# A change to a kernel

A Trainium2 kernel in raw Bass. Each change is traced through the code before it is run; then its result is given, and at the end why.

## The inputs

From the reference program:

~~~python
kernel_name = 'mk_audio_tower_d2_tok_audfeat1024_r4_049f2f'
~~~

The reference program's inputs, by name, type and shape:

~~~text
x: float32 [8, 750, 256]
L0_attn_Wq: float32 [16, 256]
L0_attn_bq: float32 [16]
L0_attn_Wk: float32 [16, 256]
L0_attn_bk: float32 [16]
L0_attn_Wv: float32 [16, 256]
L0_attn_bv: float32 [16]
L0_ffn_w_gate: float32 [704, 256]
L0_ffn_w_up: float32 [704, 256]
L0_ffn_w_down: float32 [256, 704]
L1_attn_attn_circuit_params: float32 [16, 16]
L1_attn_ffn_circuit_params: float32 [16]
L1_attn_w1: float32 [1024, 16]
L1_attn_b1: float32 [1024]
L1_attn_w2: float32 [256, 1024]
L1_attn_b2: float32 [256]
L1_attn_gamma1: float32 [256]
L1_attn_beta1: float32 [256]
L1_attn_gamma2: float32 [256]
L1_attn_beta2: float32 [256]
L1_ffn_Wg: float32 [8, 256]
L1_ffn_routing_bias: float32 [8]
L1_ffn_W1: float32 [8, 682, 256]
L1_ffn_W2: float32 [8, 682, 256]
L1_ffn_W3: float32 [8, 256, 682]
L1_ffn_Ws1: float32 [682, 256]
L1_ffn_Ws2: float32 [682, 256]
L1_ffn_Ws3: float32 [256, 682]
~~~

## The kernel

This version passes the check below. Parts that the changes do not touch are left out, as marked.

~~~python
from contextlib import ExitStack
import concourse.bass as bass
from concourse import mybir
F32 = mybir.dt.float32
F32R = mybir.dt.float32r
I32 = mybir.dt.int32
ALU = mybir.AluOpType
ACT = mybir.ActivationFunctionType
AX = mybir.AxisListType
P = 128
D = 256
KD = D // P
TILES = 24
CT = 4
CHUNKS = TILES // CT
CW = CT * P
TOK = TILES * P
HD = 16
KS = 66
FI = 704
FK = 6
BLK = 16
NF = 1024
FT = NF // P
NJ = TILES // 2
MAXG = 8
QC = 2 * 32 + HD
EXPERTS = 8
TOPK = 4
HID = 682
HK = 6
FULL = (HK - 1) * P
HT = HID - FULL
LOW = P // 2
W12_COLS = 2 * FULL + P + 8
GATE_PARTS = (slice(0, TILES - CT), slice(TILES - CT, TILES))
NORMS = ("x", "y1", "z1", "z2", "y2")
ACT_NORMS = ("y1", "z2")
EPS = 1e-5
W12 = KD * W12_COLS
W3 = HK * D
SLOT = 2 * (W12 + W3)
SCRATCH = 2752
ARENA = TILES * D + 2 * KD * TOK + 2 * SLOT + 2 * HK * CW + W12 + W3 + SCRATCH
ROUND = 1.5 * 2.0 ** 23
TWO_PI_HI = 6.28125
TWO_PI_LO = 0.0019353071795864769
INV_TWO_PI = 0.15915494309189535
HALF_PI = 1.5707963267948966
class Order:
    def __init__(self, eng, sem):
        self.eng, self.sem, self.total, self.base, self.k = eng, sem, 0, 0, 0
    def enter(self, i, per):
        self.base, self.per, self.k = self.total + i * per, per, 0
    def leave(self, rounds):
        assert self.k == self.per, (self.k, self.per)
        self.total += rounds * self.per
        self.base, self.k = self.total, 0
    def step(self, ins, alone=None):
        self.k += 1
        ins.then_inc(self.sem, 1)
        self.eng.wait_ge(self.sem, self.base + self.k)
        if alone is not None:
            self.eng.sem_inc(alone, 1)
    def settle(self):
        self.total += self.k
        self.base, self.k = self.total, 0
def tower(nc, x_rows, x_cols, wqkv, bqkv, w_gu, w_dn, cos_w1, cos_w2, vecs, wg, rbias,
          ident_in, before_in, e_w12, e_w3, out):
    ctx = ExitStack()
    with ctx:
        def sem(name):
            return ctx.enter_context(nc.semaphore(name))
        def sb(name, shape, dt=F32):
            return ctx.enter_context(nc.sbuf_tensor(name, shape, dt))
        ident = sb("ident", [P, P])
        wqkv_sb = sb("wqkv_sb", [P, KD, 3 * HD])
        bqkv_sb = sb("bqkv_sb", [P, 3 * HD])
        vec_sb = sb("vec_sb", [P, 5, D])
        wg_sb = sb("wg_sb", [P, KD, EXPERTS])
        rb_sb = sb("rb_sb", [P, EXPERTS])
        before = sb("before", [P, EXPERTS, EXPERTS])
        neg_half = sb("neg_half", [P, CT])
        norms = {}
        for kind in NORMS:
            norms[kind] = dict(stats=sb(f"stats_{kind}", [P, CT, 6]), mv=sb(f"mv_{kind}", [P, CT, 2]),
                               var_eps=sb(f"var_eps_{kind}", [P, CT]), rstd=sb(f"rstd_{kind}", [P, CT]))
        neg_mean = {kind: sb(f"neg_mean_{kind}", [P, CT]) for kind in ACT_NORMS}
        shift = {kind: sb(f"shift_{kind}", [P, CT]) for kind in ACT_NORMS}
        gates = sb("gates", [P, TILES, EXPERTS])
        weights = sb("weights", [P, TILES, EXPERTS])
        row_top = sb("row_top", [P, TILES])
        half_pi = sb("half_pi", [P, 1])
        to_round = sb("to_round", [P, 2])
        base = -(-nc.sbuf_base // 32) * 32
        sb("arena", [P, ARENA])
        def at(name, word, shape, dt=F32):
            return nc.alloc_sbuf_tensor_at(name, shape, dt, offset=base + 4 * word)
        H0 = 0
        U0 = H0 + TILES * D
        C0 = U0 + 2 * KD * TOK
        R0 = C0 + 2 * SLOT + 2 * HK * CW
        S0 = R0 + W12 + W3
        END = S0 + SCRATCH
        assert END == ARENA
        h = at("h", H0, [P, TILES, D])
        u_hi = at("u_hi", U0, [P, KD, TOK], F32R)
        u_lo = at("u_lo", U0 + KD * TOK, [P, KD, TOK], F32R)
        kT = at("kT", U0, [P, TOK], F32R)
        qT = at("qT", U0 + TOK, [P, TOK], F32R)
        o = C0
        def nxt(name, shape, dt=F32):
            nonlocal o
            n = 1
            for s in shape[1:]:
                n *= s
            t = at(name, o, shape, dt)
            o += -(-n // 8) * 8
            return t
        xT = [nxt(f"xT{i}", [P, KD, CW]) for i in range(2)]
        p_seg = nxt("p_seg", [P, CT, P])
        pT_seg = nxt("pT_seg", [P, CT, P])
        ln1 = nxt("ln1", [P, CT, D])
        ln1T = nxt("ln1T", [P, KD, CW])
        qkv = nxt("qkv", [P, CT, 3 * HD])
        kq_pack = nxt("kq_pack", [P, 2, CT, 3 * HD])
        seg_max = nxt("seg_max", [P, CT])
        seg_sum = nxt("seg_sum", [P, CT])
        seg_rec = nxt("seg_rec", [P, CT])
        v1 = nxt("v1", [P, TILES, HD + 1])
        q_st = nxt("q_st", [P, CW], F32R)
        row_max = nxt("row_max", [P, CT, CHUNKS])
        neg_max = nxt("neg_max", [P, CT])
        neg_max2 = nxt("neg_max2", [P, CT, 2])
        probs = nxt("probs", [P, 2, 2, CW])
        oT = nxt("oT", [P, CW])
        att_rec = nxt("att_rec", [P, CT])
        wq_e = nxt("wq_e", [P, FI])
        wq_t = nxt("wq_t", [P, FI])
        wq_s = nxt("wq_s", [P, 3, 64])
        assert o <= C0 + 2 * SLOT
        raw_ffn = at("raw_ffn", R0, [P, 11 * D + 2 * FI])
        raw_w12 = at("raw_w12", R0, [P, KD, W12_COLS])
        raw_w3 = at("raw_w3", R0 + W12, [P, HK, D])
        o = C0
        wgu = nxt("wgu", [P, KD, 2 * FI])
        wdn = nxt("wdn", [P, FK, D])
        w1p = nxt("w1p", [P, NF], F32R)
        xqT = nxt("xqT", [P, KD, CW])
        hqT = nxt("hqT", [P, FK, P])
        qcT = nxt("qcT", [P, CW], F32R)
        xa = nxt("xa", [P, CT, D])
        assert o <= C0 + SLOT
        o = C0 + 2 * SLOT
        w2s = nxt("w2s", [P, FT, D])
        rT = nxt("rT", [P, FT, 2 * P])
        f_t = [nxt(f"f_t{i}", [P, FI]) for i in range(2)]
        q_s = nxt("q_s", [P, 3, 64])
        qc_pack = nxt("qc_pack", [P, CT, QC])
        ones = nxt("ones", [P, P])
        assert o <= R0, (o, R0)
        o = R0
        t_a = nxt("t_a", [P, CT, D])
        t_b = nxt("t_b", [P, CT, D])
        t_c = nxt("t_c", [P, CT, D])
        x1 = nxt("x1", [P, CT, D])
        assert o <= S0
        o = S0
        xe = nxt("xe", [P, CT, D])
        xc = nxt("xc", [P, CT, D])
        g_t = nxt("g_t", [P, FI])
        assert o <= END
        raw_w1 = at("raw_w1", S0, [P, NF])
        o = C0
        slot = []
        for i in range(2):
            slot.append(dict(
                w12=[nxt(f"w12_{x}{i}", [P, KD, W12_COLS], F32R) for x in ("hi", "lo")],
                w3=nxt(f"w3_{i}", [P, HK, 2, D], F32R)))
        hid = [nxt(f"hid_{x}", [P, HK, CW], F32R) for x in ("hi", "lo")]
        assert o == R0
        raw_shared = (at("raw_shared12", C0 + SLOT + W12, [P, KD, W12_COLS]),
                      at("raw_shared3", C0 + SLOT + 2 * W12, [P, HK, 2, D]))
        o = S0
        act_t = nxt("act_t", [P, 2, CW])
        prod_t = nxt("prod_t", [P, 2, CW])
        gate_rel = nxt("gate_rel", [P, TILES, EXPERTS])
        gate_exp = nxt("gate_exp", [P, TILES, EXPERTS])
        assert o <= END
        o = C0
        beats = nxt("beats", [P, TILES, EXPERTS, EXPERTS])
        ties = nxt("ties", [P, TILES, EXPERTS, EXPERTS])
        assert o <= C0 + KD * 2 * FI + FK * D
        ps = ctx.enter_context(nc.psum_tensor("ps", [P, 8, 512], F32))
        psf = ps[:, :, :].rearrange("p b n -> p (b n)")
        names = """consts_loaded xT0_loaded xT1_loaded rows0_loaded rows1_loaded ffn_loaded w12c_loaded
        raw_loaded stored dve_order act_order stage_done waited neg_half_ready packs_zeroed
        scores_ready negmax_ready probs_ready probsT_ps probsT_ready attn_ready var_ready
        rstd_ready ln_ready lnT_ps lnT_ready qkv_ready packs_ready packsT_ps packsT_ready
        qst_ready max_scores max_free negmax2_ready negT_ps qmax_ready
        st_ready p_ready p_used oT_ready o_ps o_used
        w1p_zeroed wT_ps wT_free w1p_hi w1p_ready xq_ready xqT_ps xqT_ready gu_ready silu_ready gu_used
        hq_ready hqT_ps hqT_ready dn_ready pool_order tc_free turns_ready y1_normed red_ready cos_ready
        qc_ready qcT_ps qcT_ready rel_ps rel_ready w2_ready
        u_ready uT_ps uT_f32 uT_hi gate_ps gate_used gate_rel_ready gate_exp_ready weights_ready
        shared_loaded shared_hi shared_ready w_hi w_split h12_ready silu_done pair_free hid_hi hid_ready acc_ready acc_used""".split()
        names += [f"{what}_{kind}" for kind in NORMS for what in ("var", "rstd")]
        s = {n: sem(n) for n in names}
        block = ctx.enter_context(nc.Block())
        def stage_end(eng, n):
            eng.drain().then_inc(s["stage_done"], 1)
            eng.wait_ge(s["stage_done"], 5 * n)
        def wait_alone(eng, sem, value):
            eng.wait_ge(sem, value)
            eng.sem_inc(s["waited"], 1)
        def mm3(outp, st_hi, st_lo, mv_hi, mv_lo, start, stop):
            nc.tensor.matmul(outp, st_hi, mv_hi, start=start, stop=False)
            nc.tensor.matmul(outp, st_hi, mv_lo, start=False, stop=False)
            return nc.tensor.matmul(outp, st_lo, mv_hi, start=False, stop=stop)
        def segments(eng, scores, step):
            scores(0, 0)
            step(0, 0, True, False, True)
            with eng.Fori(0, CHUNKS // 2 - 1) as k:
                step(2 * k + 1, 1, True, True, True)
                step(2 * k + 2, 0, True, True, True)
            step(CHUNKS - 1, 1, True, True, False)
            step(CHUNKS, 0, False, True, False)
        def attention(eng, step):
            step(0, False, True, True)
            with eng.Fori(1, CHUNKS - 2) as c:
                step(c, True, True, True)
            step(CHUNKS - 2, True, True, False)
            step(CHUNKS - 1, True, False, False)
        def pipeline(eng, step):
            step(0, True, False, False)
            step(1, True, True, False)
            with eng.Fori(2, CHUNKS - 1) as i:
                step(i, True, True, True)
            step(CHUNKS - 1, True, True, True)
            step(CHUNKS, False, True, True)
            step(CHUNKS + 1, False, False, True)
        def x_follows(i, X):
            return X and not (isinstance(i, int) and i == CHUNKS - 1)
        def parts(u, half, c):
            flat3 = lambda t: t[:, :, :].rearrange("p k n -> p (k n)")
            n = W12 // CHUNKS
            w3 = slot[u]["w3"][:, bass.ds(c, 1), half, :].rearrange("p k d -> p (k d)")
            return ((flat3(slot[u]["w12"][half])[:, bass.ds(c * n, n)], flat3(raw_w12)[:, bass.ds(c * n, n)]),
                    (w3, raw_w3[:, bass.ds(c, 1), :].rearrange("p k d -> p (k d)")))
        def each_expert(eng, body):
            body(0, 1, True)
            with eng.Fori(0, EXPERTS // 2 - 1) as i:
                body(2 * i + 1, 0, True)
                body(2 * i + 2, 1, True)
            body(EXPERTS - 1, 0, True)
            body(EXPERTS, 1, False)
        def shared(half):
            return slot[1]["w12"][half][:, :, :], slot[1]["w3"][:, :, half, :]
        def shared_raw():
            return raw_shared[0][:, :, :], raw_shared[1][:, :, 1, :]
        def WT(g):
            if g < 6:
                k, j0 = g // 3, 4 * (g % 3)
                w = min(4, 11 - j0) * P
                return wgu[:, k, j0 * P:j0 * P + w], ps[:, g % 4, 0:w]
            k = 2 * (g - 6)
            return wdn[:, k:k + 2, :], ps[:, g % 4, :].rearrange("p (a n) -> p a n", a=2)
        @block.sync
        def _(sp):
            for dst, src in ((ident, ident_in), (wqkv_sb, wqkv), (bqkv_sb, bqkv), (vec_sb, vecs),
                             (wg_sb, wg), (rb_sb, rbias), (before, before_in)):
                full = tuple(slice(None) for _ in dst.shape)
                sp.dma_start(dst[full], src).then_inc(s["consts_loaded"], 16)
            def load_chunk(c, u):
                sp.dma_start(xT[u][:, :, :], x_cols[bass.ds(c, 1)].rearrange("a p k t -> p (a k) t")).then_inc(s[f"xT{u}_loaded"], 16)
                sp.dma_start(h[:, bass.ds(c * CT, CT), :],
                             x_rows[bass.ds(c, 1)].rearrange("a p t d -> p (a t) d")).then_inc(s[f"rows{u}_loaded"], 16)
# ... lines 278 to 294 left out
            def load_expert(e):
                sp.dma_start(raw_w12[:, :, :], e_w12[bass.ds(e, 1)].rearrange("a p k n -> p (a k) n")).then_inc(s["raw_loaded"], 16)
                sp.dma_start(raw_w3[:, :, :], e_w3[bass.ds(e, 1)].rearrange("a p k n -> p (a k) n")).then_inc(s["raw_loaded"], 16)
# ... lines 298 to 316 left out
            def shifts_before(i, kind):
                if kind == "y1":
                    return 0 if isinstance(i, int) and i == 1 else 2 * i - 3
                return 2 * CHUNKS - 1 if isinstance(i, int) and i == CHUNKS + 1 else 2 * i - 2
            def step(i, X, Y, Z):
                for kind, there, c in (("y1", Y, i - 1), ("z1", Z, i - 2), ("z2", Z, i - 2), ("y2", Y, i - 1),
                                       ("x", x_follows(i, X), i + 1)):
                    if not there:
                        continue
                    nm = norms[kind]
                    pool.wait_ge(s["var_" + kind], c + 1)
                    ins = nc.gpsimd.tensor_tensor(nm["rstd"][:, :], nm["var_eps"][:, :], neg_half[:, :], ALU.pow)
                    if kind in ACT_NORMS:
                        ins.then_inc(s["pool_order"], 1)
                        pool.wait_ge(s["pool_order"], shifts_before(i, kind) + 1)
                        ins = nc.gpsimd.tensor_tensor(shift[kind][:, :], neg_mean[kind][:, :], nm["rstd"][:, :], ALU.mult)
                    ins.then_inc(s["rstd_" + kind], 1)
# ... lines 334 to 338 left out
        def _(act):
            A = nc.scalar.activation
            act.sem_inc(s["packsT_ready"], 1)
            act.wait_ge(s["packs_zeroed"], 1)
            def segment_scores(i, u):
                act.wait_ge(s["negmax_ready"], i + 1)
                for t in range(CT):
                    ins = A(p_seg[:, t, :], ps[:, 0, t * P:(t + 1) * P], ACT.Exp, bias=seg_max[:, t:t + 1],
                            scale=1.0 / 16, accum_out=seg_sum[:, t:t + 1])
                ins.then_inc(s["probs_ready"], 1)
# ... lines 349 to 364 left out
            def place_queries(c):
                A(q_st[0:48, :], qT[0:48, bass.ds(c * CW, CW)].bitcast(F32), ACT.Copy).then_inc(s["qst_ready"], 1)
            def copy_maxima(c):
                act.wait_ge(s["negT_ps"], c + 1)
                A(qT[64:66, bass.ds(c * CW, CW)], ps[0:2, 5, :], ACT.Copy).then_inc(s["qmax_ready"], 1)
# ... lines 370 to 400 left out
            def ffn_steps(c):
                def silu(t):
                    act.wait_ge(s["gu_ready"], CT * c + t + 1)
                    A(g_t[:, :], psf[:, 1024:1024 + FI], ACT.Silu).then_inc(s["silu_ready"], 1)
                def hidden(t):
                    act.wait_ge(s["hqT_ps"], CT * c + t + 1)
                    A(hqT[:, :, :], psf[:, 0:FK * P].rearrange("p (k n) -> p k n", k=FK), ACT.Copy).then_inc(s["hqT_ready"], 1)
                return silu, hidden
            def circuit_steps(c):
                def cosine(j):
                    d = t_c[:, :, :] if j == 0 else t_c[:, :, 0:HD]
                    act.wait_ge(s["red_ready"], 2 * c + j + 1)
                    A(d, d, ACT.Abs).then_inc(s["act_order"], 1)
                    act.wait_ge(s["act_order"], 2 * c + j + 1)
                    A(d, d, ACT.Sin, bias=half_pi[:, :], scale=-1.0).then_inc(s["cos_ready"], 1)
                def relu(j):
                    act.wait_ge(s["rel_ps"], FT * c + j + 1)
                    f = 2 * (j % 4)
                    A(rT[:, f:f + 2, :].rearrange("p f n -> p (f n)"), ps[:, 5 + j % 2, :], ACT.Relu).then_inc(s["rel_ready"], 1)
                return cosine, relu
            def gate_exponentials(n):
                tiles = GATE_PARTS[n]
                act.wait_ge(s["gate_rel_ready"], n + 1)
                A(gate_exp[:, tiles, :], gate_rel[:, tiles, :], ACT.Exp).then_inc(s["gate_exp_ready"], 1)
            def normalise(kind, dst, c):
                act.wait_ge(s["rstd_" + kind], c + 1)
                for t in range(CT):
                    ins = A(dst[:, t, :], h[:, bass.ds(c * CT + t, 1), :].rearrange("p a d -> p (a d)"), ACT.Identity,
                            bias=shift[kind][:, t:t + 1], scale=norms[kind]["rstd"][:, t:t + 1])
                return ins
            def step(i, X, Y, Z):
                silu, hidden = ffn_steps(i)
                cosine, relu = circuit_steps(i - 1)
                y, z = i - 1, i - 2
                if not Y and not X:
                    gate_exponentials(0)
                if X:
                    act.wait_ge(s["xqT_ps"], i + 1)
                    A(xqT[:, :, :], ps[:, 0:2, :], ACT.Copy).then_inc(s["xqT_ready"], 1)
                if Y:
                    normalise("y1", t_a, y).then_inc(s["y1_normed"], 1)
                    if Z:
                        act.wait_ge(s["tc_free"], z + 1)
                    act.wait_ge(s["y1_normed"], y + 1)
                    A(t_c[:, :, :], t_a[:, :, :], ACT.Identity, bias=to_round[:, 0:1], scale=INV_TWO_PI).then_inc(s["turns_ready"], 1)
                    act.wait_ge(s["turns_ready"], 2 * y + 1)
                    A(t_c[:, :, :], t_c[:, :, :], ACT.Identity, bias=to_round[:, 1:2]).then_inc(s["turns_ready"], 1)
                if X:
                    silu(0)
                if Z:
                    normalise("z2", x1, z).then_inc(s["u_ready"], 1)
                if Y:
                    cosine(0)
                if Z:
                    act.wait_ge(s["uT_ps"], z + 1)
                    A(xa[:, :, :].rearrange("p a b -> p (a b)"), psf[:, 5 * 512:7 * 512], ACT.Copy).then_inc(s["uT_f32"], 1)
                    A(u_hi[:, :, bass.ds(z * CW, CW)], ps[:, 5:7, :], ACT.Copy).then_inc(s["uT_hi"], 1)
                if X:
                    silu(1)
                    hidden(0)
                if Y:
                    cosine(1)
                if Y:
                    act.wait_ge(s["qcT_ps"], i)
                    A(qcT[0:QC, :], ps[0:QC, 5, :], ACT.Copy).then_inc(s["qcT_ready"], 1)
                if X:
                    silu(2)
                if Y:
                    relu(0)
                    relu(1)
                    relu(2)
                    relu(3)
                if X:
                    hidden(1)
                    silu(3)
                    hidden(2)
                if Y:
                    relu(4)
                    relu(5)
                if X:
                    hidden(3)
                if Y:
                    relu(6)
                    relu(7)
# ... lines 485 to 488 left out
            def split_hi(x, u, c):
                for dst, src in parts(u, 0, c):
                    ins = A(dst, src, ACT.Copy)
                ins.then_inc(s["w_hi"], 1)
# ... lines 493 to 508 left out
        def _(dve):
            V = nc.vector
# ... lines 511 to 522 left out
            def norm_stats(kind, src, var_sem):
                nm = norms[kind]
                for t in range(CT):
                    ins = V.bn_stats(nm["stats"][:, t, :], src(t))
                od.step(ins, s["waited"])
                for t in range(CT):
                    ins = V.bn_aggr(nm["mv"][:, t, :], nm["stats"][:, t, :])
                od.step(ins)
                if kind in ACT_NORMS:
                    V.tensor_scalar(neg_mean[kind][:, :], nm["mv"][:, :, 0], -1.0, None, ALU.mult)
                V.tensor_scalar(nm["var_eps"][:, :], nm["mv"][:, :, 1], EPS, None, ALU.add).then_inc(s[var_sem], 1)
            def normalise(kind, dst, src, rstd_sem, n):
                nm = norms[kind]
                dve.wait_ge(s[rstd_sem], n)
                for t in range(CT):
                    ins = V.tensor_scalar(dst(t), src(t), nm["mv"][:, t, 0:1], nm["rstd"][:, t:t + 1], ALU.subtract, ALU.mult)
                return ins
            def segment_scores(i, u):
                dve.wait_ge(s["scores_ready"], i + 1)
                od.step(V.reduce_max(seg_rec[:, :], ps[:, 0, :].rearrange("p (a b) -> p a b", a=CT), AX.X))
                V.tensor_scalar(seg_max[:, :], seg_rec[:, :], -1.0 / 16, None, ALU.mult).then_inc(s["negmax_ready"], 1)
            def segment_step(i, u, att, proj, ahead):
                if proj:
                    c = i - 1
                    hp = h[:, bass.ds(c * CT, CT), :]
                    norm_stats("x", lambda t: hp[:, t, :], "var_ready")
                    normalise("x", lambda t: ln1[:, t, :], lambda t: hp[:, t, :], "rstd_ready", c + 1).then_inc(s["ln_ready"], 1)
                if att:
                    dve.wait_ge(s["attn_ready"], i + 1)
                    od.step(V.reciprocal(seg_rec[:, :], seg_sum[:, :]))
                    for t in range(CT):
                        hv = h[:, bass.ds(i * CT + t, 1), :].rearrange("p a d -> p (a d)")
                        ins = V.tensor_scalar(hv, psf[:, 1024 + t * D:1024 + (t + 1) * D], seg_rec[:, t:t + 1], None, ALU.mult)
                    od.step(ins, s["waited"])
                if ahead:
                    segment_scores(i + 1, 1 - u)
                if proj:
                    dve.wait_ge(s["qkv_ready"], c + 1)
                    od.step(V.tensor_tensor(qkv[:, :, :], ps[:, 6, 0:CT * 48].rearrange("p (t n) -> p t n", t=CT),
                                            bqkv_sb[:, :].unsqueeze(1).to_broadcast([P, CT, 48]), ALU.add))
                    q, k = qkv[:, :, 0:HD], qkv[:, :, HD:2 * HD]
                    qp, kp = kq_pack[:, 0], kq_pack[:, 1]
                    V.tensor_copy(qp[:, :, 0:HD].bitcast(F32R), q)
                    V.tensor_copy(kp[:, :, 0:HD].bitcast(F32R), k)
                    V.tensor_copy(qp[:, :, HD:2 * HD].bitcast(F32R), q)
                    V.tensor_copy(v1[:, bass.ds(c * CT, CT), 0:HD], qkv[:, :, 2 * HD:3 * HD])
                    od.step(V.tensor_copy(kp[:, :, 2 * HD:3 * HD].bitcast(F32R), k))
                    V.tensor_tensor(qp[:, :, 2 * HD:3 * HD], q, qp[:, :, 0:HD], ALU.subtract)
                    V.tensor_tensor(kp[:, :, HD:2 * HD], k, kp[:, :, 0:HD], ALU.subtract).then_inc(s["packs_ready"], 1)
            segment_scores(0, 0)
            segment_step(0, 0, True, False, True)
            od.settle()
            with dve.Fori(0, CHUNKS // 2 - 1) as k:
                od.enter(k, 2 * 7)
                segment_step(2 * k + 1, 1, True, True, True)
                segment_step(2 * k + 2, 0, True, True, True)
            od.leave(CHUNKS // 2 - 1)
            segment_step(CHUNKS - 1, 1, True, True, False)
            segment_step(CHUNKS, 0, False, True, False)
            od.settle()
            stage_end(dve, 1)
            def quantise(dst, src, e, cc, sc, nb, eng_od):
                v = lambda t: t.rearrange("p (b k) -> p b k", k=BLK)
                am, scl, rec = sc[:, 0, 0:nb], sc[:, 1, 0:nb], sc[:, 2, 0:nb]
                wide = lambda t: t.unsqueeze(2).to_broadcast([P, nb, BLK])
                eng_od.step(V.tensor_reduce(am, v(src), AX.X, ALU.max, apply_absolute_value=True))
                V.tensor_scalar(scl, am, 1.0 / 6, 1e-12, ALU.mult, ALU.max)
                eng_od.step(V.tensor_scalar(rec, am, (1.0 + 2.0 ** -22) / 6, 1e-12, ALU.mult, ALU.max))
                eng_od.step(V.reciprocal(am, rec))
                eng_od.step(V.tensor_tensor(v(dst), v(src), wide(am), ALU.mult))
                eng_od.step(V.tensor_scalar(e.bitcast(I32), dst.bitcast(I32), 0x7F800000, None, ALU.bitwise_and))
                eng_od.step(V.tensor_scalar(cc, e, 1.0, 1.5 * 2.0 ** 22, ALU.max, ALU.mult))
                eng_od.step(V.tensor_tensor(e, dst, cc, ALU.add))
                eng_od.step(V.tensor_tensor(e, e, cc, ALU.subtract))
                return V.tensor_tensor(v(dst), v(e), wide(scl), ALU.mult)
            dve.sem_inc(s["max_free"], 2)
            def maxima(c, g):
                for n in range(3 * g, 3 * g + 3):
                    t, kc = n // CHUNKS, n % CHUNKS
                    dve.wait_ge(s["max_scores"], c * 3 * MAXG + n + 1)
                    V.reduce_max(row_max[:, t, kc:kc + 1], ps[:, 6 + n % 2, :], AX.X).then_inc(s["max_free"], 1)
            def negate_maxima(c):
                dve.wait_ge(s["max_free"], (c + 1) * 3 * MAXG + 2)
                od.step(V.tensor_reduce(neg_max[:, :], row_max[:, :, :], AX.X, ALU.max, negate=True))
                od.step(V.tensor_copy(neg_max2[:, :, 0:1].bitcast(F32R), neg_max[:, :].unsqueeze(2)))
                V.tensor_tensor(neg_max2[:, :, 1:2], neg_max[:, :].unsqueeze(2), neg_max2[:, :, 0:1], ALU.subtract).then_inc(s["negmax2_ready"], 1)
            def add_attention(c):
                dve.wait_ge(s["o_ps"], c + 1)
                o4 = ps[:, 5, 0:CT * 17].rearrange("p (t n) -> p t n", t=CT)
                od.step(V.reciprocal(att_rec[:, :].unsqueeze(2), o4[:, :, HD:HD + 1]))
                for t in range(CT):
                    hv = h[:, bass.ds(c * CT + t, 1), :].rearrange("p a (g d) -> p (a g) d", d=HD)
                    ins = V.scalar_tensor_tensor(hv, o4[:, t, 0:HD].unsqueeze(1).to_broadcast([P, HD, HD]),
                                                 att_rec[:, t:t + 1], hv, ALU.mult, ALU.add)
                ins.then_inc(s["o_used"], 1)
            def attend(c, prev, ahead, place):
                if ahead:
                    maxima(c + 1, 0)
                if prev:
                    add_attention(c - 1)
                if ahead:
                    for g in range(1, MAXG):
                        maxima(c + 1, g)
                    negate_maxima(c + 1)
                part = raw_ffn[:, bass.ds(c * FI, FI)]
                od.step(quantise(part, part, wq_e[:, 0:FI], wq_t[:, 0:FI], wq_s, FI // BLK, od), s["waited"])
            for g in range(MAXG):
                maxima(0, g)
            negate_maxima(0)
            dve.wait_ge(s["ffn_loaded"], 32)
            attend(0, False, True, True)
            od.settle()
            with dve.Fori(1, CHUNKS - 2) as c:
                od.enter(c - 1, 12)
                attend(c, True, True, True)
            od.leave(CHUNKS - 3)
            attend(CHUNKS - 2, True, True, False)
            attend(CHUNKS - 1, True, False, False)
            add_attention(CHUNKS - 1)
            od.settle()
            stage_end(dve, 2)
            V.memset(w1p[0:96, :].bitcast(F32), 0.0).then_inc(s["w1p_zeroed"], 1)
            V.memset(ones[0:1, :], 1.0)
            od.step(V.memset(qc_pack[:, :, :], 0.0))
            V.memset(qc_pack[:, :, HD:HD + 1], 1.0)
            V.memset(qc_pack[:, :, 32 + HD:33 + HD], 1.0)
            dve.wait_ge(s["w1p_hi"], 3)
            V.tensor_tensor(w1p[32:33 + HD, :], raw_w1[32:33 + HD, :], w1p[32:33 + HD, :].bitcast(F32), ALU.subtract).then_inc(s["w1p_ready"], 1)
            dve.wait_ge(s["w1p_ready"], 1)
            od.settle()
            flat = lambda t: t[:, :, :].rearrange("p a b -> p (a b)")
            tiles = lambda b: lambda t: b[:, t, :]
            def product(c, t):
                n = CT * c + t
                f = f_t[t % 2][:, :]
                dve.wait_ge(s["silu_ready"], n + 1)
                V.tensor_tensor(f, g_t[:, :], psf[:, 1024 + FI:1024 + 2 * FI], ALU.mult).then_inc(s["gu_used"], 1)
                dve.wait_ge(s["gu_used"], n + 2)
                ins = quantise(f, f, flat(xe)[:, 0:FI], flat(xc)[:, 0:FI], q_s, FI // BLK, od)
                if t > 0:
                    ins = add_down(c, t - 1)
                ins.then_inc(s["hq_ready"], 1)
            def add_down(c, t):
                wait_alone(dve, s["dn_ready"], CT * c + t + 1)
                hv = h[:, bass.ds(c * CT + t, 1), :].rearrange("p a d -> p (a d)")
                return V.tensor_tensor(hv, psf[:, 768:1024], hv, ALU.add)
            def less_turns(dst, turns, src, tmp):
                od.step(V.scalar_tensor_tensor(tmp, turns, -TWO_PI_HI, src, ALU.mult, ALU.add))
                V.scalar_tensor_tensor(dst, turns, -TWO_PI_LO, tmp, ALU.mult, ALU.add).then_inc(s["red_ready"], 1)
            def gate_softmax(n):
                tiles = GATE_PARTS[n]
                nt = tiles.stop - tiles.start
                g, w, top = gates[:, tiles, :], weights[:, tiles, :], row_top[:, tiles]
                wide, square = [P, nt, EXPERTS], [P, nt, EXPERTS, EXPERTS]
                g_j, g_e = g.unsqueeze(2).to_broadcast(square), g.unsqueeze(3).to_broadcast(square)
                b, e = beats[:, tiles, :, :], ties[:, tiles, :, :]
                dve.wait_ge(s["gate_used"], CHUNKS - 1 + n)
                od.step(V.reduce_max(top, g, AX.X))
                V.tensor_tensor(gate_rel[:, tiles, :], g, top.unsqueeze(2).to_broadcast(wide), ALU.subtract).then_inc(s["gate_rel_ready"], 1)
                V.tensor_tensor(b, g_j, g_e, ALU.is_gt)
                od.step(V.tensor_tensor(e, g_j, g_e, ALU.is_equal))
                od.step(V.tensor_tensor(e, e, before[:, :, :].unsqueeze(1).to_broadcast(square), ALU.mult))
                od.step(V.tensor_tensor(b, b, e, ALU.add))
                od.step(V.reduce_sum(w, b, AX.X))
                od.step(V.tensor_scalar(w, w, TOPK - 0.5, None, ALU.is_lt))
                dve.wait_ge(s["gate_exp_ready"], n + 1)
                od.step(V.tensor_tensor(w, w, gate_exp[:, tiles, :], ALU.mult))
                od.step(V.reduce_sum(top, w, AX.X))
                od.step(V.reciprocal(top, top))
                V.tensor_tensor(w, w, top.unsqueeze(2).to_broadcast(wide), ALU.mult).then_inc(s["weights_ready"], 1)
                dve.wait_ge(s["weights_ready"], n + 1)
            def running_products(z, c, j):
                dve.wait_ge(s["cos_ready"], 2 * c + j + 1)
                for w in (1, 2, 4, 8):
                    runs = z.rearrange("p g (r e) -> p g r e", e=2 * w)
                    if z.shape[1] > CT:
                        runs = z.rearrange("p g (r e) -> p (g r) e", e=2 * w)
                        upper, last = runs[:, :, w:2 * w], runs[:, :, w - 1:w]
                    else:
                        upper, last = runs[:, :, :, w:2 * w], runs[:, :, :, w - 1:w]
                    od.step(V.tensor_tensor(upper, upper, last.to_broadcast(list(upper.shape)), ALU.mult))
            def affine_norm(kind, dst, src, gamma, beta, c, read_sem=None):
                nm = norms[kind]
                dve.wait_ge(s["rstd_" + kind], c + 1)
                for t in range(CT):
                    ins = V.scalar_tensor_tensor(dst[:, t, :], src[:, t, :], nm["mv"][:, t, 0:1], vec_sb[:, gamma, :], ALU.subtract, ALU.mult)
                if read_sem is not None:
                    ins.then_inc(s[read_sem], 1)
                    dve.wait_ge(s[read_sem], c + 1)
                else:
                    od.step(ins)
                for t in range(CT):
                    ins = V.scalar_tensor_tensor(dst[:, t, :], dst[:, t, :], nm["rstd"][:, t:t + 1], vec_sb[:, beta, :], ALU.mult, ALU.add)
                return ins
            def step(i, X, Y, Z):
                y, z = i - 1, i - 2
                hx, hy, hz = (h[:, bass.ds(c * CT, CT), :] if there else None for c, there in ((i, X), (y, Y), (z, Z)))
                if X:
                    od.step(normalise("x", tiles(xa), tiles(hx), "rstd_x", i + 1))
                    ins = quantise(flat(xa), flat(xa), flat(xe), flat(xc), q_s, 64, od)
                    if not Y:
                        ins.then_inc(s["xq_ready"], 1)
                if Y:
                    ins = add_down(y, CT - 1)
                    if X:
                        ins.then_inc(s["xq_ready"], 1)
                        dve.wait_ge(s["xq_ready"], i + 1)
                    else:
                        od.step(ins)
                    norm_stats("y1", tiles(hy), "var_y1")
                if Z:
                    dve.wait_ge(s["w2_ready"], CT * z + CT)
                    for a, bank in ((0, 7), (2, 5)):
                        ins = V.tensor_tensor(t_c[:, a:a + 2, :], ps[:, bank, :].rearrange("p (t d) -> p t d", t=2), x1[:, a:a + 2, :], ALU.add)
                    od.step(ins, s["waited"])
                    norm_stats("z1", tiles(t_c), "var_z1")
                if isinstance(i, int) and i == 0:
                    for n, (hi, lo, raw) in enumerate(zip(shared(0), shared(1), shared_raw())):
                        dve.wait_ge(s["shared_hi"], n + 1)
                        V.tensor_tensor(lo, raw, hi.bitcast(F32), ALU.subtract).then_inc(s["shared_ready"], 1)
                if Z:
                    od.step(affine_norm("z1", x1, t_c, 2, 3, z, "tc_free"))
                    od.step(V.tensor_tensor(hz, hz, x1[:, :, :], ALU.add), s["waited"])
                    norm_stats("z2", tiles(hz), "var_z2")
                if Y:
# ... lines 748 to 755 left out
                if Z:
                    dve.wait_ge(s["uT_hi"], z + 1)
                    cols = bass.ds(z * CW, CW)
                    V.tensor_tensor(u_lo[:, :, cols], flat(xa).rearrange("p (k n) -> p k n", k=KD), u_hi[:, :, cols].bitcast(F32), ALU.subtract)
                cs = t_c[:, :, 0:HD]
                if Y:
                    od.step(affine_norm("y2", x1, t_c, 0, 1, y))
                    od.step(V.tensor_scalar(cs, x1[:, :, 0:HD], INV_TWO_PI, ROUND, ALU.mult, ALU.add))
                    od.step(V.tensor_scalar(cs, cs, ROUND, None, ALU.subtract))
                    less_turns(cs, cs, x1[:, :, 0:HD], t_b[:, :, 0:HD])
                if Z:
# ... lines 767 to 769 left out
                if Y:
                    running_products(cs, y, 1)
                    V.tensor_copy(qc_pack[:, :, 0:HD].bitcast(F32R), cs)
                    od.step(V.tensor_copy(qc_pack[:, :, 32:32 + HD].bitcast(F32R), cs))
                    V.tensor_tensor(qc_pack[:, :, 64:64 + HD], cs, qc_pack[:, :, 0:HD], ALU.subtract).then_inc(s["qc_ready"], 1)
                for t in range(1, CT):
                    if t == 2 and x_follows(i, X):
# ... lines 777 to 779 left out
            def chunk_stats(c):
                norm_stats("x", tiles(h[:, bass.ds(c * CT, CT), :]), "var_x")
            chunk_stats(0)
            step(0, True, False, False)
            step(1, True, True, False)
            od.settle()
            with dve.Fori(2, CHUNKS - 1) as i:
# ... lines 787 to 789 left out
            step(CHUNKS - 1, True, True, True)
            step(CHUNKS, False, True, True)
            gate_softmax(0)
            step(CHUNKS + 1, False, False, True)
            od.settle()
            stage_end(dve, 3)
            dve.sem_inc(s["pair_free"], 2)
            gate_softmax(1)
            def split_lo(u, c):
                for (dst, src), (hi, _) in zip(parts(u, 1, c), parts(u, 0, c)):
                    ins = V.tensor_tensor(dst, src, hi.bitcast(F32), ALU.subtract)
                ins.then_inc(s["w_split"], 1)
            def expert(x, u, then_split):
                with dve.Fori(0, CHUNKS) as c:
                    m = x * CHUNKS + c
                    for k in range(HK):
# ... lines 806 to 814 left out
                        dve.wait_ge(s["hid_hi"], n + 1)
                        V.tensor_tensor(lo, prod_t[0:r, k % 2, :], hid[0][0:r, k, :].bitcast(F32), ALU.subtract).then_inc(s["hid_ready"], 1)
                    if then_split:
                        dve.wait_ge(s["w_hi"], m + 1)
# ... lines 819 to 834 left out
        def _(pe):
            M = nc.tensor.matmul
            def T(outp, in_, rows=P):
                return nc.tensor.transpose(outp, in_, ident[0:rows, 0:rows])
            pe.wait_ge(s["consts_loaded"], 16 * 7)
            pe.sem_inc(s["p_used"], 2)
            def segment_scores(i, u):
                loads = 16 * (i // 2 + 1) if isinstance(i, int) else 8 * (i + 2 - u)
                pe.wait_ge(s[f"xT{u}_loaded"], loads)
                pe.wait_ge(s[f"rows{u}_loaded"], loads)
                for t in range(CT):
                    for k in range(KD):
                        x = xT[u][:, k, t * P:(t + 1) * P]
                        ins = M(ps[:, 0, t * P:(t + 1) * P], x, x, start=k == 0, stop=k == KD - 1)
                ins.then_inc(s["scores_ready"], 1)
# ... lines 850 to 884 left out
            def for_maxima(c, n):
                t, kc = n // CHUNKS, n % CHUNKS
                pe.wait_ge(s["max_free"], c * 3 * MAXG + n + 1)
                M(ps[:, 6 + n % 2, :], q_st[0:48, t * P:(t + 1) * P], kT[0:48, kc * CW:(kc + 1) * CW],
                  start=True, stop=True).then_inc(s["max_scores"], 1)
            def transpose_maxima(c):
                pe.wait_ge(s["negmax2_ready"], c + 1)
                for t in range(CT):
                    ins = T(ps[0:2, 5, t * P:(t + 1) * P], neg_max2[:, t, :])
                ins.then_inc(s["negT_ps"], 1)
            def scores(c, j):
                for a in range(2):
                    kt = 2 * j + a
                    ins = M(ps[:, 2 * (j % 2) + a, :], kT[0:KS, kt * P:(kt + 1) * P],
                            qT[0:KS, bass.ds(c * CW, CW)], start=True, stop=True)
                ins.then_inc(s["st_ready"], 1)
            def transpose_output(c):
                pe.wait_ge(s["o_used"], c + 1)
                wait_alone(pe, s["oT_ready"], c + 1)
                for t in range(CT):
                    ins = T(ps[:, 5, t * 17:(t + 1) * 17], oT[0:17, t * P:(t + 1) * P], 17)
                ins.then_inc(s["o_ps"], 1)
            def attend(c, prev, ahead, place):
                if ahead:
                    pe.wait_ge(s["qst_ready"], c + 2)
                for j in range(NJ):
                    if j < NJ - 1:
                        scores(c, j + 1)
                    elif ahead:
                        pe.wait_ge(s["qmax_ready"], c + 2)
                        scores(c + 1, 0)
                    if j < MAXG and ahead:
                        for_maxima(c + 1, 3 * j)
                        for_maxima(c + 1, 3 * j + 1)
                    if j == MAXG + 1 and ahead:
                        transpose_maxima(c + 1)
                    if j == 0 and prev:
                        transpose_output(c - 1)
                    pe.wait_ge(s["p_ready"], c * NJ + j + 1)
                    for a in range(2):
                        kt = 2 * j + a
                        ins = M(ps[0:17, 4, :], v1[:, kt, :], probs[:, j % 2, a, :], start=kt == 0, stop=kt == TILES - 1)
                        if a == 0 and j < MAXG and ahead:
                            for_maxima(c + 1, 3 * j + 2)
                    ins.then_inc(s["p_used"], 1)
            pe.wait_ge(s["qst_ready"], 1)
            for n in range(3 * MAXG):
                for_maxima(0, n)
            transpose_maxima(0)
            pe.wait_ge(s["qmax_ready"], 1)
            scores(0, 0)
            attention(pe, attend)
            transpose_output(CHUNKS - 1)
            stage_end(pe, 2)
            for g in range(9):
                if g >= 4:
                    pe.wait_ge(s["wT_free"], g - 3)
                if g < 6:
                    k, j0 = g // 3, 4 * (g % 3)
                    for j in range(j0, min(j0 + 4, 11)):
                        ins = T(ps[:, g % 4, (j - j0) * P:(j - j0 + 1) * P], raw_ffn[:, j * D + k * P:j * D + (k + 1) * P])
                else:
                    for a in range(2):
                        k = 2 * (g - 6) + a
                        r = min(P, FI - k * P)
                        for n in range(2):
                            c0 = 11 * D + n * FI + k * P
                            ins = T(ps[0:r, g % 4, a * D + n * P:a * D + (n + 1) * P], raw_ffn[:, c0:c0 + r])
                ins.then_inc(s["wT_ps"], 1)
            pe.wait_ge(s["wT_free"], 9)
            def ffn_steps(c):
                def gate_up(t):
                    tt = slice(t * P, (t + 1) * P)
                    pe.wait_ge(s["gu_used"], CT * c + t + 1)
                    for b in range(3):
                        w = min(512, 2 * FI - 512 * b)
                        for k in range(KD):
                            ins = M(ps[:, 2 + b, 0:w], xqT[:, k, tt], wgu[:, k, 512 * b:512 * b + w],
                                    start=k == 0, stop=k == KD - 1)
                    ins.then_inc(s["gu_ready"], 1)
                def hidden(t):
                    pe.wait_ge(s["hq_ready"], CT * c + t + 1)
                    for k in range(FK):
                        r = min(P, FI - k * P)
                        ins = T(psf[0:r, k * P:(k + 1) * P], f_t[t % 2][:, k * P:k * P + r])
                    ins.then_inc(s["hqT_ps"], 1)
                def down(t):
                    pe.wait_ge(s["hqT_ready"], CT * c + t + 1)
                    for k in range(FK):
                        r = min(P, FI - k * P)
                        ins = M(psf[:, 768:1024], hqT[0:r, k, :], wdn[0:r, k, :], start=k == 0, stop=k == FK - 1)
                    ins.then_inc(s["dn_ready"], 1)
                return gate_up, hidden, down
            def circuit_steps(c):
                def rel(j):
                    if j >= 2:
                        pe.wait_ge(s["rel_ready"], FT * c + j - 1)
                    for a in range(2):
                        f = 2 * (j % 4) + a
                        ins = M(ps[:, 5 + j % 2, a * 256:(a + 1) * 256], w1p[0:QC, f * P:(f + 1) * P],
                                qcT[0:QC, (j // 4) * 256:(j // 4 + 1) * 256], start=True, stop=True)
                    ins.then_inc(s["rel_ps"], 1)
                def w2(n):
                    hf, t = n // 2, n % 2
                    pe.wait_ge(s["rel_ready"], FT * c + 4 * hf + 4)
                    if n == 0 and (not isinstance(c, int) or c > 0):
                        pe.wait_ge(s["gate_used"], c)
                    o = ps[:, (7, 5)[hf], t * D:(t + 1) * D]
                    for f in range(FT):
                        M(o, rT[:, f, t * P:(t + 1) * P], w2s[:, f, :], start=f == 0, stop=False)
                    M(o, ones[0:1, :], vec_sb[0:1, 4, :], start=False, stop=True).then_inc(s["w2_ready"], 1)
                return rel, w2
            def step(i, X, Y, Z):
                gate_up, hidden, down = ffn_steps(i)
                rel, w2 = circuit_steps(i - 1)
                z = i - 2
                if X:
                    pe.wait_ge(s["xq_ready"], i + 1)
                    for k in range(KD):
                        for t in range(CT):
                            ins = T(ps[:, k, t * P:(t + 1) * P], xa[:, t, k * P:(k + 1) * P])
                    ins.then_inc(s["xqT_ps"], 1)
                if X:
                    pe.wait_ge(s["xqT_ready"], i + 1)
                    gate_up(0)
                if Z:
                    pe.wait_ge(s["u_ready"], z + 1)
                    for k in range(KD):
                        for t in range(CT):
                            ins = T(ps[:, 5 + k, t * P:(t + 1) * P], x1[:, t, k * P:(k + 1) * P])
                    ins.then_inc(s["uT_ps"], 1)
                if X:
                    gate_up(1)
                if Z:
                    pe.wait_ge(s["uT_f32"], z + 1)
                    uTc = xa[:, :, :].rearrange("p a b -> p (a b)").rearrange("p (k n) -> p k n", k=KD)
                    for t in range(CT):
                        for k in range(KD):
                            ins = M(ps[:, 7, t * EXPERTS:(t + 1) * EXPERTS], uTc[:, k, t * P:(t + 1) * P], wg_sb[:, k, :],
                                    start=k == 0, stop=k == KD - 1)
                    ins.then_inc(s["gate_ps"], 1)
                if X:
                    hidden(0)
                    down(0)
                if Y:
                    pe.wait_ge(s["qc_ready"], i)
                    if Z:
                        pe.wait_ge(s["uT_hi"], z + 1)
                    for t in range(CT):
                        ins = T(ps[0:QC, 5, t * P:(t + 1) * P], qc_pack[:, t, :])
                    ins.then_inc(s["qcT_ps"], 1)
                if X:
                    gate_up(2)
                if Y:
                    pe.wait_ge(s["qcT_ready"], i)
                    for j in range(4):
                        rel(j)
                if X:
                    hidden(1)
                    gate_up(3)
                    down(1)
                if Y:
                    w2(0)
                if X:
                    hidden(2)
                    down(2)
                if Y:
                    w2(1)
                    rel(4)
                    rel(5)
                if X:
                    hidden(3)
                    down(3)
                if Y:
                    rel(6)
                    rel(7)
                    w2(2)
                    w2(3)
            pipeline(pe, step)
            stage_end(pe, 3)
            def expert(x, u, then_split):
                w = slot[u]
                if isinstance(x, int) and x == 0:
                    pe.wait_ge(s["shared_ready"], 2)
                else:
                    wait_alone(pe, s["w_split"], x * CHUNKS)
                with pe.Fori(0, CHUNKS) as c:
                    m = x * CHUNKS + c
                    cols = bass.ds(c * CW, CW)
                    for k in range(HK):
                        pe.wait_ge(s["pair_free"], m * HK + k + 1)
                        for v in range(2 if k < HK - 1 else 1):
                            for d in range(KD):
                                a0 = v * FULL + k * P if k < HK - 1 else 2 * FULL
                                a = slice(a0, a0 + P)
                                ins = mm3(ps[:, 2 * (k % 2) + v, :], w["w12"][0][:, d, a], w["w12"][1][:, d, a],
                                          u_hi[:, d, cols], u_lo[:, d, cols], d == 0, d == KD - 1)
                        ins.then_inc(s["h12_ready"], 1)
                    pe.wait_ge(s["acc_used"], m * 2 * CT + 1)
                    for k in range(HK):
                        pe.wait_ge(s["hid_ready"], m * HK + k + 1)
                        for t in range(CT):
                            tt = slice(t * P, (t + 1) * P)
                            hi_lo = w["w3"][:, k, :, :].rearrange("p a d -> p (a d)")
                            ins = M(ps[:, 4 + t, :], hid[0][:, k, tt], hi_lo, start=k == 0, stop=k == HK - 1)
                            if k < HK - 1:
                                M(ps[:, 4 + t, 0:D], hid[1][:, k, tt], w["w3"][:, k, 0, :], start=False, stop=False)
                    ins.then_inc(s["acc_ready"], 1)
            each_expert(pe, expert)
def kernel(**inputs):
    import numpy as np
# ... lines 1096 to 1100 left out
    B, S, _ = f("x").shape
# ... lines 1102 to 1107 left out
    def by_k(w, k):
        return c(w.reshape(k, P, -1).transpose(1, 0, 2))
    def wide(*vs):
        return c(np.broadcast_to(np.stack(vs)[None], (P, len(vs), vs[0].shape[-1])))
    def expert(w1, w2, w3):
        w12 = np.zeros((D, W12_COLS), np.float32)
        tail = 2 * FULL
        w12[:, :FULL], w12[:, FULL:tail] = w1[:FULL].T, w2[:FULL].T
        w12[:, tail:tail + HT], w12[:, tail + LOW:tail + LOW + HT] = w1[FULL:].T, w2[FULL:].T
        wo = np.zeros((HK * P, D), np.float32)
        wo[:HID] = w3.T
        wo[FULL + LOW:FULL + LOW + HT] = w3.T[FULL:]
        return by_k(w12, KD), by_k(wo, HK)
# ... lines 1121 to 1125 left out
    arrays = dict(
# ... lines 1127 to 1131 left out
        ident_in=np.eye(P, dtype=np.float32),
        before_in=c(np.broadcast_to(np.tril(np.ones((EXPERTS, EXPERTS), np.float32), -1), (P, EXPERTS, EXPERTS))),
        e_w12=np.stack([w for w, _ in ex]), e_w3=np.stack([w for _, w in ex]))
    nc = bacc.Bacc("TRN2", target_bir_lowering=False, num_devices=1)
    args = []
    for n, a in arrays.items():
        arrays[n] = a = c(a)
        args.append(nc.dram_tensor(n, a.shape, mb.dt.from_np(a.dtype), kind="ExternalInput").ap())
    out = nc.dram_tensor("out", (CHUNKS, P, CT, D), F32, kind="ExternalOutput").ap()
# ... lines 1141 to 1144 left out
~~~

## The check

Each version is built for the chip and then run in the instruction-level simulator with its race detector on. The run must end, and the outputs must be finite and agree with the reference within bounds. A version can fail by a data race, a semaphore race, a deadlock, NaN or inf, wrong values, a read of memory that it has not written, or a refusal by the build. The simulator fills memory that was never written with NaN and refuses most reads of bytes that still belong to an earlier tile.

## Change 1, to the kernel above

~~~diff
--- before.py
+++ after.py
@@ -157,13 +157,14 @@
         f_t = [nxt(f"f_t{i}", [P, FI]) for i in range(2)]
         q_s = nxt("q_s", [P, 3, 64])
         qc_pack = nxt("qc_pack", [P, CT, QC])
-        ones = nxt("ones", [P, P])
+        ones = nxt("ones", [P, P], F32R)
         assert o <= R0, (o, R0)
         o = R0
         t_a = nxt("t_a", [P, CT, D])
         t_b = nxt("t_b", [P, CT, D])
         t_c = nxt("t_c", [P, CT, D])
         x1 = nxt("x1", [P, CT, D])
+        b2_pack = nxt("b2_pack", [P, D], F32R)
         assert o <= S0
         o = S0
         xe = nxt("xe", [P, CT, D])
@@ -642,8 +643,12 @@
             od.settle()
             stage_end(dve, 2)
             V.memset(w1p[0:96, :].bitcast(F32), 0.0).then_inc(s["w1p_zeroed"], 1)
-            V.memset(ones[0:1, :], 1.0)
+            V.memset(ones[0:64, :].bitcast(F32), 0.0)
+            V.tensor_copy(b2_pack[0:64, :], vec_sb[0:64, 4, :])
             od.step(V.memset(qc_pack[:, :, :], 0.0))
+            for row in (0, 32):
+                V.memset(ones[row:row + 1, :].bitcast(F32), 1.0)
+            V.tensor_tensor(b2_pack[32:33, :], vec_sb[32:33, 4, :], b2_pack[32:33, :].bitcast(F32), ALU.subtract)
             V.memset(qc_pack[:, :, HD:HD + 1], 1.0)
             V.memset(qc_pack[:, :, 32 + HD:33 + HD], 1.0)
             dve.wait_ge(s["w1p_hi"], 3)
@@ -992,7 +997,7 @@
                     o = ps[:, (7, 5)[hf], t * D:(t + 1) * D]
                     for f in range(FT):
                         M(o, rT[:, f, t * P:(t + 1) * P], w2s[:, f, :], start=f == 0, stop=False)
-                    M(o, ones[0:1, :], vec_sb[0:1, 4, :], start=False, stop=True).then_inc(s["w2_ready"], 1)
+                    M(o, ones[0:64, :], b2_pack[0:64, :], start=False, stop=True).then_inc(s["w2_ready"], 1)
                 return rel, w2
             def step(i, X, Y, Z):
                 gate_up, hidden, down = ffn_steps(i)
~~~

### Trace

1. Hunks in order.
   - `ones` becomes F32R, same shape and place.
   - `b2_pack` [P, 256] F32R is added after `x1` in the R0 region.
   - DVE zeroes `ones[0:64]`, copies `vec_sb[0:64, 4, :]` into `b2_pack[0:64]`, sets rows 0 and 32 of `ones` to 1, and puts a residual in `b2_pack` row 32.
   - The last PE matmul of `w2` takes 64 rows of `ones` and `b2_pack`, into banks 7 and 5.

2. Space. W12_COLS = 1280 + 128 + 8 = 1416, so W12 = 2832. W3 = 6·256 = 1536. S0 − R0 = 4368 words. The four tiles take 4·1024 = 4096, and `b2_pack` takes 4096..4351. 4352 ≤ 4368, so `assert o <= S0` holds. `ones` has the same byte size, so `assert o <= R0` is unaffected.

3. Arithmetic. Is the bias still right? Row 0 is 1 × rounded b2 and row 32 is 1 × (b2 − rounded b2). `ones` is zero in the other rows of 0..63, and `b2_pack` is filled there by the copy of `vec_sb`. `wide(*vs)` broadcasts its vectors over all P partitions, which suits row 32 holding b2. The sum is b2 in two parts, so the values agree.

4. Operand legality. Both matmul operands are F32R with K = 64 from partition 0; the output is [128, 256] fp32 inside one bank. The DVE instructions start at partitions 0 or 32, and the residual's two SBUF inputs both start in quadrant 1, so the Vector hang rule about different start quadrants does not apply. The memsets through `.bitcast(F32)` have the form of the `w1p` memset, and 0 and 1 are exact in any rounding. The copy and the subtraction write the F32R tile directly. Nothing here points to a refusal.

5. DVE order. Does the residual read `b2_pack[32:33]` before the copy lands? Between them stands `od.step(V.memset(qc_pack...))`, which waits for a later DVE instruction in the strict FIFO. The same wait separates the zeroing of `ones` from the ones written into rows 0 and 32. These pairs close. PE reads both tiles only in `w2`, after `rel_ready`, which follows `qcT_ready`, `qcT_ps` and `qc_ready`. That last increment comes from DVE after all of these writes. Closed.

6. Who else owns words R0+4096..R0+4351? `raw_ffn = at("raw_ffn", R0, [P, 11 * D + 2 * FI])` has 2816 + 1408 = 4224 words. It overlaps `b2_pack` in words 4096..4223, which are `b2_pack` columns 0..127. Are those words live when DVE writes? In stage 2 DVE quantises six parts of 704, c = 0..5, exactly 4224 words, so they hold the down-projection weights.

7. PE reads them after `stage_end(pe, 2)`, in the loop `for g in range(9)`. For g = 8, k = 4 and 5. With n = 1, c0 = 2816 + 704 + 128k. k = 4 reads 4032..4159; k = 5 has r = min(128, 704 − 640) = 64 and reads 4160..4223. Together they cover every overlapped word, on all partitions. With n = 0 the last word is 3519, outside the overlap.

8. What orders DVE's `V.tensor_copy(b2_pack[0:64, :], ...)` against g = 8? DVE passes `stage_end(dve, 2)`, issues the `w1p` and `ones` memsets, then the copy at once. The stage barrier lies before both accesses and orders neither against the other. PE at g = 8 first needs `wT_free` ≥ 5, so it runs after several transposes and evacuations. No DVE wait on `wT_ps` or `wT_free` precedes the copy; `w1p_hi` is waited on only after the copy and the residual. Nothing printed makes either engine wait for the other here.

9. The old tiles at R0 cover the same `raw_ffn`. Are they hit too? `t_a` is first written by ACT after `xqT_ps`, which PE issues after `pe.wait_ge(s["wT_free"], 9)`. `x1` and the others come later still. The early preamble writes went to `w1p`, `ones` and `qc_pack`, all outside R0. The new tile is thus the first R0 tile written before the transposes finish.

10. Consequence. The write of partitions 0..63 and the transpose read share bytes with no edge. If the copy wins, `wdn` also receives bias values in place of weights, giving finite wrong values. The race detector sees the unordered pair whichever comes first. At the far end, `raw_w3` covers the tile as well, but the expert load's waits are left out.

11. Weighing: layout, arithmetic, types and the producer-to-`w2` chain close. The certain fault is the unordered DVE write of `b2_pack` against PE's g = 8 read of `raw_ffn`. It exists on every schedule and precedes any output comparison, so a data race is forecast.

Verdict before the run: it fails with a data race (chance of passing: 3 in 100).

### Result

The version failed with a data race.

~~~text
RaceCondition: Single-core race (core 0)
READ(raw_ffn_76) without proper synchronization with prior op WRITE(b2_pack_97) which is DVE instruction #430, but this READ is only synchronized with DVE instructions through #428.
Prior Instruction I-2181 : DVE TensorCopy out=[dt.float32r@b2_pack_97_set:[[256, 64], [1, 256]]] in=[dt.float32@vec_sb_set+1024:[[1280, 64], [1, 256]]] 
Current Instruction I-5326 :  PE Matmult out=[dt.float32@ps_set+128:[[4096, 128], [1, 128]]] in=[dt.float32@ident_set:[[128, 128], [1, 128]], dt.float32@raw_ffn_76_set+4032:[[4224, 128], [1, 128]]] start_tensor_calc=True stop_tensor_calc=True is_transpose=True tile_size=(128, 128) tile_position=(0, 0) 
~~~

## Trying a fix

Step 8 found this. The READ at `raw_ffn` offset 4032 is the k = 4, n = 1 transpose of g = 8. The WRITE is DVE #430, the `b2_pack` copy; PE is synchronized only through #428. The repair tried here holds DVE until all nine `wT_ps` increments.

~~~diff
--- before.py
+++ after.py
@@ -645,4 +645,5 @@
             V.memset(w1p[0:96, :].bitcast(F32), 0.0).then_inc(s["w1p_zeroed"], 1)
             V.memset(ones[0:64, :].bitcast(F32), 0.0)
+            dve.wait_ge(s["wT_ps"], 9)
             V.tensor_copy(b2_pack[0:64, :], vec_sb[0:64, 4, :])
             od.step(V.memset(qc_pack[:, :, :], 0.0))
~~~

The ninth increment sits on the last transpose of g = 8, so both `b2_pack` writes follow every read of `raw_ffn`. DVE holds no `wT_free` increment in its printed code, and `w1p_zeroed` is sent before the new wait. A deadlock remains possible only if a left-out evacuation needs, directly or through another engine, an increment that DVE makes after the new wait, such as `w1p_ready`. The left-out expert load could still meet `b2_pack`, but `x1` in the same `raw_w3` range is used after the last `w2`. Both risks look small. Chance of passing: 88 in 100.

The patched version passed the check.

The pass confirms that the wait orders the `b2_pack` writes after the g = 8 reads and that no left-out wait deadlocks on it; the patched version was not run on a chip. It cures the fault and keeps the whole change. It gives up the overlap of the later DVE preamble, including the `qc_pack` memsets, with the transposes. The try could not read the left-out evacuations; the pass shows only that the five `wT_free` increments for which g = 8 waits do not need an increment that DVE makes after the new wait, such as `w1p_ready`.

## Why change 1 failed

The deciding rule comes from the message: a read must be synchronized with the prior write to its bytes. Before the change the printed code wrote none of `t_a`, `t_b`, `t_c` and `x1` until PE had passed `pe.wait_ge(s["wT_free"], 9)`, so their reuse of the `raw_ffn` words was safe. The direction of the edge matters as well: one that put the copy first would still leave wrong data, because the weights are live until g = 8 is transposed.

A chip would be exposed too: the Trainium skill calls unsynced concurrent access to one memory a real hazard. There the copy would likely land first, since g = 8 waits for five increments of `wT_free`, and bias values would enter `wdn` (not run).

The trace in hindsight. Steps 6 to 8 decided it, and they hold: the shared words, the reads of g = 8 and the missing edge after the stage barrier. Step 10 left `raw_w3` open because the waits of the expert load are left out. The patched version keeps that overlap and passed, so the check met no race there.

To carry over. When a tile is added to a hand-placed arena, compare its words with every alias made by `at(...)` over that region, and check that every read and write of the old bytes, by any engine or DMA, is ordered before the new tile's first write, and that the new tile's last use is ordered before the next write by a later alias. A stage barrier before both accesses does not order them.
